# Gated retention block with rotary embedding, layer norms and gated feed-forward

A Trainium2 kernel in raw Bass, and a series of changes to it. Each change is traced through the code, then its result is given.

The kernel runs 128-token tiles through a software pipeline of slots, four tiles to a sequence; the first and last slots are unrolled in Python and the middle ones run in a `Fori` over sequences. PE projects, scores, recalls the running `state` and runs the feed-forward, with most fp32 operands split into high and low parts. ACT copies PSUM results and rounds high parts, DVE rotates, masks, gates and normalises, Pool forms low parts and inverse deviations, and SP moves data by DMA. Each `b_head` bank holds the scores of two heads in columns 0 to 255 and their outputs in columns 256 to 511. Semaphores that rise once per tile, such as `masked`, `o_done` and `y_ready`, order producers and consumers, often also between two instructions of one engine.

## The inputs

The reference program's inputs, by name, type and shape:

~~~text
L0_attn_x: float32 [8, 512, 256]
L0_attn_Wq: float32 [256, 256]
L0_attn_Wk: float32 [256, 256]
L0_attn_Wv: float32 [256, 512]
L0_attn_Wg: float32 [256, 512]
L0_attn_Wo: float32 [512, 256]
L0_attn_gn_weight: float32 [128]
L0_ffn_w_gate: int32 [768, 256]
L0_ffn_w_up: int32 [768, 256]
L0_ffn_w_down: int32 [256, 768]
~~~

## The kernel

This version passes the check below. Parts that the changes do not touch are left out, as marked.

~~~python
from contextlib import ExitStack
import numpy as np
import concourse.bass as bass
from concourse import mybir
F32 = mybir.dt.float32
F32R = mybir.dt.float32r
I32 = mybir.dt.int32
ALU = mybir.AluOpType
ACT = mybir.ActivationFunctionType
P = 128
D = 256
KD = D // P
H = 4
DK = 64
DV = 128
V = H * DV
HID = 768
HB = HID // P
SEQ = 512
TS = SEQ // P
EPS = 1e-5
ROPE_BASE = 10000.0
SCALE = float(np.float32(1.0 / 127.0))
X1T_LAG, DOWN_LAG = 3, 6
WARM_UP = 2
FFN_LAG = 4
# ... lines 27 to 37 left out
def build_block(nc, xT, x, w_proj, w_o, gn, w_ffn, rope, out):
    tokens = x.shape[0]
    NT = tokens // P
    NSEQ = NT // TS
    LAST = NT + DOWN_LAG + 1
    FIRST_LOOP = 2
    with ExitStack() as ctx:
        def sb(name, shape, dt=F32):
            return ctx.enter_context(nc.sbuf_tensor(name, shape, dt))
        def bank(name):
            return ctx.enter_context(nc.psum_tensor(name, [P, 512], F32))
        def sem(name):
            return ctx.enter_context(nc.semaphore(name))
# ... lines 51 to 56 left out
        NF = KD * 2 * HID + HB * D
        NFP = 6
# ... lines 59 to 72 left out
        def ffn_part(c):
            return slice(c * NF // NFP, (c + 1) * NF // NFP)
        def gate_up(w, k, kind, hb):
            at = (k * 2 + kind) * HID + hb * P
            return w[:, at:at + P]
        def down_w(w, hb):
            at = KD * 2 * HID + hb * D
            return w[:, at:at + D]
# ... lines 81 to 158 left out
        stored = [sem(f"stored{r}") for r in range(2)]
        def half(h):
            return slice((h % 2) * DK, (h % 2 + 1) * DK)
        def scores_of(h):
            return b_head[h % 2][:, (h // 2) * P:(h // 2 + 1) * P]
        def o_of(h):
            return b_head[h % 2][:, 256 + (h // 2) * DV:256 + (h // 2 + 1) * DV]
        def exists(n, lo=0):
            return not isinstance(n, int) or lo <= n < NT
        def is_slot(s, n):
            return isinstance(s, int) and s == n
        def ffn_slot(s):
            return not isinstance(s, int) or FFN_LAG <= s < NT + FFN_LAG
        def sparse(s):
            return isinstance(s, int) and 0 <= s < FFN_LAG
        def states_to(q, t):
            return 3 * q + min(t + 1, TS - 1)
        def row_bank(t, k):
            return b_rows[(5 * t + k) % 2]
        def walk_and_drain(eng, slot, drain):
# ... lines 179 to 185 left out
            drain()
        def back(q, t, lag):
            d = t - lag
            return q + d // TS, d % TS
        block = ctx.enter_context(nc.Block())
        @block.sync
        def _(sp):
            def load_xT(pair, ring):
                sp.dma_start(xT_raw[:, ring], xT[:, :, bass.ds(pair * 2 * P, 2 * P)]).then_inc(xT_in[ring], 16)
            def load_x(pair, ring):
                rows = x[bass.ds(pair * 2 * P, 2 * P), :].rearrange("(a p) d -> p a d", p=P)
                sp.dma_start(x_sb[:, 2 * ring:2 * ring + 2, :], rows).then_inc(x_in[ring], 16)
            def load_w_proj(c):
                for k in range(KD):
                    sp.dma_start(wp_raw[:, c, k], w_proj[:, c, k]).then_inc(wp_in[KD * c + k], 16)
            load_xT(0, 0)
            load_w_proj(0)
            load_w_proj(1)
            sp.dma_start(rope_sb[:, 0], rope[:, 0]).then_inc(rope_in[0], 16)
            load_w_proj(2)
            sp.dma_start(rope_sb[:, 1], rope[:, 1]).then_inc(rope_in[1], 16)
            load_xT(1, 1)
            sp.dma_start(wo_raw[:], w_o).then_inc(wo_in, 16)
            sp.dma_start(gn_sb[:], gn).then_inc(gn_in, 16)
            load_x(0, 0)
            sp.wait_ge(wp_split, 2 * KD)
            for k in range(KD):
                sp.wait_ge(wp_split_g[k], 1)
            for c in range(NFP):
                if c == 1:
                    sp.wait_ge(xT_split, 2)
                    load_xT(2, 0)
                if c == 2:
                    sp.dma_start(rope_sb[:, 2], rope[:, 2]).then_inc(rope_in[2], 16)
                sp.dma_start(wf_int[:, ffn_part(c)], w_ffn[:, ffn_part(c)]).then_inc(wf_in[c], 16)
            sp.dma_start(rope_sb[:, 3], rope[:, 3]).then_inc(rope_in[3], 16)
            load_x(1, 1)
            def slot(s, q, t):
                if t % 2 == 1 and not is_slot(s, 1):
                    ring = t // 2
                    pair = 2 * q + t // 2 + 2
                    if not isinstance(s, int) or 2 * pair < NT:
                        sp.wait_ge(xT_split, s + 1)
                        load_xT(pair, ring)
                m = s - 3
                if t % 2 == 0 and exists(m) and (not isinstance(s, int) or m + 4 < NT):
                    qm, tm = back(q, t, 3)
                    sp.wait_ge(z1_ready, m + 1)
                    load_x(2 * qm + tm // 2 + 2, tm // 2)
                n = s - DOWN_LAG - 1
                if exists(n):
                    tn = back(q, t, DOWN_LAG + 1)[1]
                    sp.wait_ge(x2_ready, n + 1)
                    sp.dma_start(out[bass.ds(n * P, P), :], x2[:, tn % 2, :]).then_inc(stored[tn % 2], 16)
            def drain():
                for s in range(NT, LAST):
                    slot(s, s // TS, s % TS)
                for r in range(2):
                    sp.wait_ge(stored[r], 16 * (NT // 2))
            walk_and_drain(sp, lambda s, q, t, ahead: slot(s, q, t), drain)
        @block.tensor
        def _(pe):
            def wait_bank(s, k, stages):
                n, banks = len(stages), 2 if len(stages) == len(row_stages) else 1
                for d in range(banks, 6 * n, banks):
# ... lines 251 to 253 left out
                    if exists(m):
                        pe.wait_ge(read, m + 1)
                        return
            row_stages = [(0, rot_parts), (0, v_copied), (0, g_gated), (2, z1_ready), (DOWN_LAG, z2_ready)]
            turn_stages = [(1, qkT_kept), (X1T_LAG, x1T_split), (2, yT_split)]
            def split_product(dst, stat, mov, begun=False, more=False):
                n = len(stat)
                for i in range(n):
                    (sh, sl), (mh, ml) = stat[i], mov[i]
                    passes = [(sh, mh), (sh, ml), (sl, mh)]
                    passes = [p for p in passes if p[0] is not None and p[1] is not None]
                    for j, (a, b) in enumerate(passes):
                        mm = pe.matmul(dst, a, b, start=(i == 0 and j == 0 and not begun),
                                       stop=(i == n - 1 and j == len(passes) - 1 and not more),
                                   skip_group_check=begun or more)
                return mm
            def turn_qk(s, q, t):
                n, tn = s - 1, back(q, t, 1)[1]
                if exists(n):
                    pe.wait_ge(rotated, n + 1)
                    wait_bank(s, 0, turn_stages)
                    for b in range(4):
                        mm = pe.transpose(b_turn[:, b * P:(b + 1) * P], qk[:, tn % 2, b * P:(b + 1) * P], ident[:])
                    mm.then_inc(qkT_done, 1)
            def project(s, q, t, c, done):
                if not exists(s):
                    return
                ring, at = (t // 2) % 2, (t % 2) * P
                stat = [(xT_hi[:, ring, k, at:at + P], xT_lo[:, ring, k, at:at + P]) for k in range(KD)]
                mov = [(wp_hi[:, c, k, :], wp_lo[:, c, k, :]) for k in range(KD)]
                if c == 0:
                    pe.wait_ge(xT_split, s + 1)
                wait_bank(s, c, row_stages)
                if is_slot(s, 0):
                    for k in range(KD):
                        if c < 2:
                            pe.wait_ge(wp_split, KD * c + k + 1)
                        else:
                            pe.wait_ge(wp_split_g[k], 1)
                        mm = split_product(row_bank(t, c)[:], stat[k:k + 1], mov[k:k + 1], k > 0, k < KD - 1)
                else:
                    mm = split_product(row_bank(t, c)[:], stat, mov)
                mm.then_inc(done, 1)
            def recall_and_score(s, q, t):
                n, (qn, tn) = s - 1, back(q, t, 1)
                if exists(n):
                    pe.wait_ge(qkT_kept, n + 1)
                    if exists(n - 1):
                        pe.wait_ge(masked, n)
                        pe.wait_ge(y_ready, n)
                    if tn > 0:
                        pe.wait_ge(state_kept, states_to(qn, tn - 1))
                        for h in range(H):
                            pe.matmul(o_of(h), qkT[half(h), h // 2], state[half(h), h // 2],
                                      start=h < 2, stop=False, skip_group_check=True)
                    for h in range(H):
                        mm = pe.matmul(scores_of(h), qkT[half(h), 2 + h // 2], qkT[half(h), h // 2],
                                       start=(tn == 0 and h < 2), stop=True, skip_group_check=True)
                    mm.then_inc(scores_done, 1)
            def turn_x1(s, q, t, free=None):
                n, tn = s - X1T_LAG, back(q, t, X1T_LAG)[1]
                if exists(n):
                    pe.wait_ge(x1_ready, n + 1)
                    if free:
                        pe.wait_ge(*free)
                    else:
                        wait_bank(s, 1, turn_stages)
                    for k in range(KD):
                        mm = pe.transpose(b_turn[:, k * P:(k + 1) * P], x1[:, tn, k * P:(k + 1) * P], ident[:])
                    mm.then_inc(x1T_done, 1)
            def retain(s, q, t):
                n, (qn, tn) = s - 1, back(q, t, 1)
                if not exists(n):
                    return
                pe.wait_ge(masked, n + 1)
                pe.wait_ge(v_copied, n + 1)
                for h in range(H):
                    mm = pe.matmul(o_of(h), attn[:, h, :], v_sb[:, tn % 2, h * DV:(h + 1) * DV],
                                   start=False, stop=True, skip_group_check=True)
                mm.then_inc(o_done, 1)
            def update_state(s, q, t):
                n, (qn, tn) = s - 1, back(q, t, 1)
                if exists(n) and tn < TS - 1:
                    if tn == 0 and exists(n - 2):
                        pe.wait_ge(state_kept, states_to(qn, tn) - 1)
                    pe.wait_ge(kv_split, states_to(qn, tn))
                    for pr in range(2):
                        cols, vals = slice(pr * P, (pr + 1) * P), slice(pr * 256, (pr + 1) * 256)
                        mm = split_product(b_state[:, vals], [(k_hi[:, cols], k_lo[:, cols])],
                                           [(v_hi[:, vals], v_lo[:, vals])], begun=(tn > 0 or pr > 0),
                                           more=(tn < TS - 2))
                    mm.then_inc(state_done, 1)
            def turn_y(s, q, t, free=None):
                n = s - 2
                if exists(n):
                    pe.wait_ge(y_ready, n + 1)
                    if free:
                        pe.wait_ge(*free)
                    else:
                        wait_bank(s, 2, turn_stages)
                    for h in range(H):
                        mm = pe.transpose(b_turn[:, h * P:(h + 1) * P], y[:, h * P:(h + 1) * P], ident[:])
                    mm.then_inc(yT_done, 1)
            def gate_up_block(s, q, t, j, wide):
                if not ffn_slot(s):
                    return
                f, ring = s - FFN_LAG, ((t - FFN_LAG) // 2) % 2
                hb, dst = 3 * (t % 2) + j, b_ffn[(3 * t + j) % 2]
                if j == 0:
                    pe.wait_ge(x1T_split, s - 2 if t % 2 == 0 else s - 3)
                if j == 2:
                    pe.wait_ge(h_ready[0], f + 1)
                elif exists(f - 1):
                    pe.wait_ge(h_ready[j + 1], f)
                mov = [(x1T_hi[:, ring, k, :], x1T_lo[:, ring, k, :]) for k in range(KD)]
                for kind in range(2):
                    stat = [(gate_up(wf_hi, k, kind, hb), gate_up(wf_lo, k, kind, hb) if wide else None)
                            for k in range(KD)]
                    mm = split_product(dst[:, kind * 256:(kind + 1) * 256], stat, mov)
                mm.then_inc(ffn_done[j], 1)
            def attention_out(s, q, t):
                n = s - 2
                if exists(n):
                    pe.wait_ge(yT_split, n + 1)
                    if is_slot(s, 2):
                        pe.wait_ge(wo_split, 1)
                    wait_bank(s, 3, row_stages)
                    stat = [(yT_hi[:, h * P:(h + 1) * P], yT_lo[:, h * P:(h + 1) * P]) for h in range(H)]
                    mov = [(wo_hi[:, h, :], wo_lo[:, h, :]) for h in range(H)]
                    split_product(row_bank(t, 3)[:, 0:D], stat, mov).then_inc(wo_done, 1)
            def down(s, q, t, wide, parts=(0, 1, 2)):
                n = s - DOWN_LAG
                if not exists(n):
                    return
                ring, at = ((t - DOWN_LAG) // 2) % 2, (t % 2) * P
                if 0 in parts:
                    wait_bank(s, 4, row_stages)
                for j in parts:
                    pe.wait_ge(h_split[j], s - FFN_LAG if t % 2 == 0 else s - FFN_LAG - 1)
                    stat = [(h_hi[:, ring, hb, at:at + P], h_lo[:, ring, hb, at:at + P]) for hb in (j, 3 + j)]
                    mov = [(down_w(wf_hi, hb), down_w(wf_lo, hb) if wide else None) for hb in (j, 3 + j)]
                    mm = split_product(row_bank(t, 4)[:, 0:D], stat, mov, j > 0, j < 2)
                if 2 in parts:
                    mm.then_inc(down_done, 1)
            def sum_wide():
                pe.wait_ge(low_squared, NFP)
                pe.matmul(b_ffn[0][:, 0:NFP], ones[:], wide_rows[:], start=True, stop=True).then_inc(wide_summed, 1)
            def first_half(s, q, t, wide):
                turn_qk(s, q, t)
                project(s, q, t, 0, qk_done)
                gate_up_block(s - 1, q, t - 1, 2, wide)
                project(s, q, t, 1, v_done)
                recall_and_score(s, q, t)
                turn_x1(s, q, t)
                project(s, q, t, 2, g_done)
                if is_slot(s, 2):
                    turn_y(s, q, t)
                retain(s, q, t)
                if is_slot(s, FFN_LAG):
                    sum_wide()
                if not is_slot(s, 2):
                    turn_y(s, q, t)
                update_state(s, q, t)
            def second_half(s, q, t, wide):
                gate_up_block(s, q, t, 0, wide)
                gate_up_block(s, q, t, 1, wide)
                attention_out(s, q, t)
                down(s, q, t, wide)
            def slot(s, q, t, wide):
                first_half(s, q, t, wide)
                second_half(s, q, t, wide)
            def last_slot(wide):
                s, q, t = NT - 1, NSEQ - 1, TS - 1
                first_half(s, q, t, wide)
                gate_up_block(s, q, t, 0, wide)
                turn_qk(NT, NSEQ, 0)
                attention_out(s, q, t)
                gate_up_block(s, q, t, 1, wide)
                down(s, q, t, wide, (0,))
                recall_and_score(NT, NSEQ, 0)
                down(s, q, t, wide, (1, 2))
                turn_y(NT, NSEQ, 0, free=(qkT_kept, NT))
                retain(NT, NSEQ, 0)
            def drain(wide):
                q = NSEQ
                at = lambda t: (NT + t, q, t)
                gate_up_block(*at(-1), 2, wide)
                turn_x1(*at(0), free=(yT_split, NT - 1))
                down(*at(0), wide, (0, 1))
                attention_out(*at(0))
                down(*at(0), wide, (2,))
                turn_y(*at(1), free=(x1T_split, NT - 2))
                gate_up_block(*at(0), 0, wide)
                gate_up_block(*at(0), 1, wide)
                attention_out(*at(1))
                gate_up_block(*at(0), 2, wide)
                gate_up_block(*at(1), 0, wide)
                turn_x1(*at(1), free=(yT_split, NT))
# ... lines 452 to 468 left out
                down(*at(5), wide, (2,))
            def rest(wide):
                second_half(FFN_LAG, FFN_LAG // TS, FFN_LAG % TS, wide)
                for s in range(FFN_LAG + 1, FIRST_LOOP * TS):
                    slot(s, s // TS, s % TS, wide)
                with pe.Fori(FIRST_LOOP, NSEQ - 1) as q:
                    for t in range(TS):
                        slot(TS * q + t, q, t, wide)
                for s in range(NT - TS, NT - 1):
                    slot(s, s // TS, s % TS, wide)
                last_slot(wide)
                drain(wide)
            pe.wait_ge(filled, 1)
            for _ in range(WARM_UP):
                pe.matmul(b_ffn[1][:], ones[:], attn[:].rearrange("p a b -> p (a b)"), start=True, stop=True)
            pe.wait_ge(consts, 1)
            for s in range(FFN_LAG):
                slot(s, s // TS, s % TS, False)
            first_half(FFN_LAG, FFN_LAG // TS, FFN_LAG % TS, False)
            pe.wait_ge(wide_known, 2)
            some_wide = pe.value_load(wide_flag[0:1, 0:1])
            with pe.If(some_wide == 0):
                rest(False)
            with pe.Else():
                rest(True)
        @block.scalar
        def _(act):
            def split_xT(s, q, t):
                ring, at = t // 2, (t % 2) * P
                act.wait_ge(xT_in[ring], 16 * (q + 1))
                if exists(s - 4):
                    act.wait_ge(g_done, s - 3)
                act.copy(xT_hi[:, ring, :, at:at + P], xT_raw[:, ring, :, at:at + P]).then_inc(xT_high, 1)
            def keep_qk(s, q, t):
                n = s - 1
                if exists(n):
                    act.wait_ge(qkT_done, n + 1)
                    if exists(n - 1):
                        act.wait_ge(o_done, n)
                    act.copy(qkT[:], b_turn[:].rearrange("p (b n) -> p b n", b=4)).then_inc(qkT_kept, 1)
            def keep_x1(s, q, t):
                n, tn = s - 4, back(q, t, 4)[1]
                if exists(n):
                    act.wait_ge(x1_ready, n + 1)
                    if is_slot(s, FFN_LAG):
                        act.wait_ge(low_squared, NFP - 2)
                    if exists(n - 4):
                        act.wait_ge(z2_ready, n - 3)
                    act.copy(x1_late[:, tn, :], x1[:, tn, :]).then_inc(x1_kept, 1)
            def copy_v(s, q, t):
                if exists(s):
                    act.wait_ge(v_done, s + 1)
                    if exists(s - 2):
                        act.wait_ge(o_done, s - 1)
                        act.wait_ge(kv_split, states_to(*back(q, t, 2)))
                    act.copy(v_sb[:, t % 2], row_bank(t, 1)[:]).then_inc(v_copied, 1)
            def split_kv(s, q, t):
                if exists(s) and t < TS - 1:
                    act.wait_ge(rotated, s + 1)
                    act.wait_ge(v_copied, s + 1)
                    if exists(s - 1):
                        act.wait_ge(state_done, states_to(*back(q, t, 1)))
                    act.copy(k_hi[:], qk[:, t % 2, 256:512])
                    act.copy(v_hi[:], v_sb[:, t % 2]).then_inc(kv_high, 1)
# ... lines 533 to 541 left out
            def gate_v(s, q, t):
                if exists(s):
                    act.wait_ge(g_done, s + 1)
                    if exists(s - 2):
                        act.wait_ge(y_ready, s - 1)
                    act.activation(g_sb[:, t % 2], row_bank(t, 2)[:], ACT.Silu).then_inc(g_gated, 1)
            def split_y(s, q, t):
                n = s - 2
                if exists(n):
                    act.wait_ge(yT_done, n + 1)
                    if exists(n - 1):
                        act.wait_ge(wo_done, n)
                    act.copy(yT_hi[:], b_turn[:]).then_inc(yT_high, 1)
            def mean_squares(s, q, t):
                n, tn = s - 1, back(q, t, 1)[1]
                if exists(n):
                    act.wait_ge(o_done, n + 1)
# ... lines 559 to 565 left out
            def keep_state(s, q, t):
                qn, tn = back(q, t, 1)
                if exists(s - 1) and tn < TS - 1:
                    act.wait_ge(state_done, states_to(qn, tn))
                    for a in range(2):
                        rows = slice(a * DK, (a + 1) * DK)
                        last = act.copy(state[rows], b_state[rows].rearrange(
                            "p (c n) -> p c n", c=2)[:, :, a * DV:(a + 1) * DV])
                    last.then_inc(state_kept, 1)
            def gate(s, t, j):
                if not ffn_slot(s):
# ... lines 577 to 584 left out
            def split_h(s, t, j):
                if not ffn_slot(s):
                    return
                hb, u, f = 3 * (t % 2) + j, (3 * t + j) % 2, s - FFN_LAG
                act.wait_ge(h_ready[j], f + 1)
                if exists(f - 4):
                    act.wait_ge(down_done, f - 2 if t % 2 == 0 else f - 3)
                act.copy(h_hi[:, ((t - FFN_LAG) // 2) % 2, hb], h_full[:, u]).then_inc(h_high[j], 1)
            def split_ffn(c):
                act.wait_ge(wf_in[c], 16)
                act.copy(wf_hi[:, ffn_part(c)], wf_int[:, ffn_part(c)]).then_inc(wf_high, 1)
            def sum_low_ffn(c):
                act.wait_ge(wf_split, c + 1)
                act.activation(wf_int[:, ffn_part(c)].bitcast(F32), wf_lo[:, ffn_part(c)].bitcast(F32), ACT.Square,
                               accum_out=wide_rows[:, c:c + 1]).then_inc(low_squared, 1)
            act.wait_ge(filled, 1)
            act.activation(silu_first[:], half_neg[:, 0:1], ACT.Silu)
# ... lines 602 to 607 left out
            def slot(s, q, t, ahead):
                keep_qk(s, q, t)
                if sparse(s - 1):
                    split_kv(s - 1, *back(q, t, 1))
                gate(s - 1, t - 1, 2)
                if ahead:
                    split_xT(s + 2, *back(q, t, -2))
                keep_x1(s, q, t)
                copy_v(s, q, t)
                if is_slot(s, 1) or is_slot(s, 2) or is_slot(s, 3):
                    split_ffn((0, 1, 4)[s - 1])
                split_h(s - 1, t - 1, 2)
                split_x1T(s, q, t)
                if is_slot(s, FFN_LAG):
                    sum_low_ffn(4)
                    sum_low_ffn(5)
                gate_v(s, q, t)
                if is_slot(s, 2) or is_slot(s, 3):
                    split_ffn(2 if s == 2 else 5)
                split_y(s, q, t)
                mean_squares(s, q, t)
                keep_state(s, q, t)
                if is_slot(s, 2):
                    split_ffn(3)
                    sum_low_ffn(0)
                if is_slot(s, 3):
                    for c in range(1, 4):
                        sum_low_ffn(c)
                gate(s, t, 0)
                if is_slot(s, NT - 1):
                    keep_qk(NT, NSEQ, 0)
                    split_h(s, t, 0)
                    gate(s, t, 1)
                else:
                    gate(s, t, 1)
                    split_h(s, t, 0)
                split_h(s, t, 1)
                if is_slot(s, NT - 1):
                    split_y(NT, NSEQ, 0)
                if not sparse(s):
                    split_kv(s, q, t)
# ... lines 649 to 679 left out
        def _(dve):
            def split_w_proj(c, k, signal):
                dve.wait_ge(wp_high, KD * c + k + 1)
                dve.tensor_tensor(wp_lo[:, c, k], wp_raw[:, c, k], wp_hi[:, c, k].bitcast(F32),
                                  ALU.subtract).then_inc(signal, 1)
            def halves(ap):
                return ap.rearrange("p (c e f) -> p c e f", e=2, f=DK // 2)
            def split_ffn(c):
                part = ffn_part(c)
                dve.wait_ge(wf_high, c + 1)
                dve.tensor_tensor(wf_lo[:, part], wf_int[:, part], wf_hi[:, part].bitcast(F32),
                                  ALU.subtract).then_inc(wf_split, 1)
            def split_wo():
                dve.wait_ge(wo_scaled, 1)
                dve.tensor_copy(wo_hi[:], wo_raw[:]).then_inc(wo_high, 1)
                dve.wait_ge(wo_high, 1)
                dve.tensor_tensor(wo_lo[:], wo_raw[:], wo_hi[:].bitcast(F32), ALU.subtract).then_inc(wo_split, 1)
            def tell_wide():
                dve.wait_ge(wide_summed, 1)
                dve.tensor_scalar(wide_rows[:], b_ffn[0][:, 0:NFP], 0.0, None, ALU.not_equal, ALU.add,
                                  accum_out=wide_parts[:]).then_inc(wide_known, 1)
                dve.wait_ge(wide_known, 1)
                dve.tensor_copy(wide_flag[:], wide_parts[:]).then_inc(wide_known, 1)
            def moments_2(n, tn, waited=False):
                if exists(n):
                    if not waited:
                        dve.wait_ge(z2_stats, n + 1)
                    dve.bn_aggr(mv2[:, tn % 2], st2[:, tn % 2]).then_inc(z2_moments, 1)
            def rotate_cos(s, q, t):
                n7 = s - DOWN_LAG - 1
                if exists(s):
                    dve.wait_ge(qk_done, s + 1)
                    if exists(n7):
                        dve.wait_ge(z2_stats, n7 + 1)
                    if isinstance(s, int) and s < TS:
                        dve.wait_ge(rope_in[s], 16)
                    if exists(s - 1):
                        dve.wait_ge(rotated, s)
                    both = rope_sb[:, t, 0].unsqueeze(2).broadcast_to((P, 2 * H, 2, DK // 2))
                    dve.tensor_tensor(halves(rot_c[:]), halves(row_bank(t, 0)[:]), both, ALU.mult)
            def rotate_sin(s, q, t):
                if exists(s):
                    src, sin = halves(row_bank(t, 0)[:]), rope_sb[:, t, 1]
                    for e in range(2):
                        last = dve.tensor_tensor(halves(rot_s[:])[:, :, e], src[:, :, 1 - e], sin, ALU.mult)
                    last.then_inc(rot_parts, 1)
            def rotate(s, q, t):
                if exists(s):
                    dve.wait_ge(rot_parts, s + 1)
                    if exists(s - 2):
                        dve.wait_ge(qkT_done, s - 1)
                        dve.wait_ge(kv_split, states_to(*back(q, t, 2)))
                    for e, sign in ((0, ALU.subtract), (1, ALU.add)):
                        last = dve.tensor_tensor(halves(qk[:, t % 2])[:, :, e], halves(rot_c[:])[:, :, e],
                                                 halves(rot_s[:])[:, :, e], sign)
                    last.then_inc(rotated, 1)
            def hidden(s, t, j):
                if not ffn_slot(s):
                    return
                u, f = (3 * t + j) % 2, s - FFN_LAG
                dve.wait_ge(silu_done[j], f + 1)
                if j == 2:
                    dve.wait_ge(h_split[0], f + 1)
                elif exists(f - 1):
                    dve.wait_ge(h_split[j + 1], f)
                dve.tensor_tensor(h_full[:, u], b_ffn[u][:, 256:512], act_g[:, u], ALU.mult).then_inc(h_ready[j], 1)
            def norm_1(s, q, t):
                n, tn = s - X1T_LAG, back(q, t, X1T_LAG)[1]
                if exists(n):
                    dve.wait_ge(z1_rstd, n + 1)
                    if exists(n - 4):
                        dve.wait_ge(x1_kept, n - 3)
                        dve.wait_ge(x1T_done, n - 3)
                    dve.tensor_scalar(x1[:, tn, :], z1[:], mv1[:, 0:1], rs1[:, 0:1], ALU.subtract,
                                      ALU.mult).then_inc(x1_ready, 1)
            def norm_2(s, q, t):
                n, (qn, tn) = s - DOWN_LAG - 1, back(q, t, DOWN_LAG + 1)
                r = tn % 2
                if exists(n):
                    dve.wait_ge(z2_rstd, n + 1)
                    if exists(n - 2):
                        dve.wait_ge(stored[r], 16 * (2 * qn + tn // 2))
                    dve.tensor_scalar(x2[:, r, :], z2[:, r, :], mv2[:, r, 0:1], rs2[:, r, 0:1], ALU.subtract,
                                      ALU.mult).then_inc(x2_ready, 1)
            def mask(s, q, t):
                n = s - 1
                if exists(n):
                    dve.wait_ge(scores_done, n + 1)
                    if is_slot(s, 1):
                        dve.wait_ge(consts, 1)
                    if exists(n - 1):
                        dve.wait_ge(o_done, n)
                    by_half = attn[:].rearrange("p (c a) n -> p a c n", a=2)
                    for a in range(2):
                        last = dve.tensor_tensor(by_half[:, a], b_head[a][:, 0:256].rearrange("p (c n) -> p c n", c=2),
                                                 causal[:].unsqueeze(1).broadcast_to((P, 2, P)), ALU.mult)
                    last.then_inc(masked, 1)
# ... lines 777 to 784 left out
            def split_y(s, q, t):
                n = s - 2
                if exists(n):
                    dve.wait_ge(yT_high, n + 1)
                    dve.tensor_tensor(yT_lo[:], b_turn[:], yT_hi[:].bitcast(F32), ALU.subtract).then_inc(yT_split, 1)
            def gated_output(s, q, t):
                n, tn = s - 1, back(q, t, 1)[1]
                if exists(n):
                    dve.wait_ge(rms_ready, n + 1)
                    dve.wait_ge(g_gated, n + 1)
                    if exists(n - 1):
                        dve.wait_ge(yT_done, n)
                    for h in range(H):
                        cols = slice(h * DV, (h + 1) * DV)
                        last = dve.scalar_tensor_tensor(y[:, cols], o_of(h), rms[:, tn % 2, h:h + 1],
                                                        g_sb[:, tn % 2, cols], ALU.mult, ALU.mult)
                    last.then_inc(y_ready, 1)
            def residual_1(s, q, t):
                n, (qn, tn) = s - 2, back(q, t, 2)
                if exists(n):
                    dve.wait_ge(wo_done, n + 1)
                    dve.wait_ge(x_in[tn // 2], 16 * (qn + 1))
                    if exists(n - 1):
                        dve.wait_ge(x1_ready, n)
                    dve.tensor_tensor(z1[:], row_bank(t, 3)[:, 0:D], x_sb[:, tn, :], ALU.add).then_inc(z1_ready, 1)
                    dve.wait_ge(z1_ready, n + 1)
                    dve.bn_stats(st1[:], z1[:]).then_inc(z1_stats, 1)
            def moments_1(n, waited=False):
                if exists(n):
                    if not waited:
                        dve.wait_ge(z1_stats, n + 1)
                    dve.bn_aggr(mv1[:], st1[:]).then_inc(z1_moments, 1)
            def residual_2(s, q, t):
                n, tn = s - DOWN_LAG, back(q, t, DOWN_LAG)[1]
                if exists(n):
                    dve.wait_ge(down_done, n + 1)
                    dve.wait_ge(x1_kept, n + 1)
                    if exists(n - 2):
                        dve.wait_ge(x2_ready, n - 1)
                    if exists(s - 2):
                        dve.wait_ge(z1_stats, s - 1)
                    dve.scalar_tensor_tensor(z2[:, tn % 2], row_bank(t, 4)[:, 0:D], SCALE * SCALE, x1_late[:, tn, :],
                                             ALU.mult, ALU.add).then_inc(z2_ready, 1)
            def stats_2(s, q, t):
                n, tn = s - DOWN_LAG, back(q, t, DOWN_LAG)[1]
                if exists(n):
                    dve.wait_ge(z2_ready, n + 1)
                    dve.bn_stats(st2[:, tn % 2], z2[:, tn % 2]).then_inc(z2_stats, 1)
            def early(s):
                return isinstance(s, int) and 1 <= s < FFN_LAG
            for c in range(2):
                for k in range(KD):
                    split_w_proj(c, k, wp_split)
            def slot(s, q, t):
                n2, n6, (q7, t7) = s - 2, s - DOWN_LAG, back(q, t, DOWN_LAG + 1)
                if early(s - 1):
                    gated_output(s - 1, *back(q, t, 1))
                rotate_cos(s, q, t)
                moments_2(n6 - 1, t7, waited=True)
                rotate_sin(s, q, t)
                if is_slot(s, 0):
                    split_w_proj(2, 1, wp_split_g[1])
                hidden(s - 1, t - 1, 2)
                norm_1(s, q, t)
                norm_2(s, q, t)
                mask(s, q, t)
                rotate(s, q, t)
                if is_slot(s, 1):
                    split_ffn(0)
                    split_wo()
                if is_slot(s, 2):
                    split_ffn(1)
                split_x1T(s, q, t)
                if is_slot(s, 3):
                    split_ffn(3)
                    split_ffn(4)
                if is_slot(s, FFN_LAG):
                    tell_wide()
                split_y(s, q, t)
                if is_slot(s, 2):
                    split_ffn(2)
                if is_slot(s, 3):
                    split_ffn(5)
                if is_slot(s, NT - 1):
                    hidden(s, t, 0)
                    gated_output(s, q, t)
                    residual_1(s, q, t)
                    hidden(s, t, 1)
                    mask(NT, NSEQ, 0)
                    split_y(NT, NSEQ, 0)
                else:
                    hidden(s, t, 0)
                    hidden(s, t, 1)
                    residual_1(s, q, t)
                    if not early(s):
                        gated_output(s, q, t)
                residual_2(s, q, t)
                moments_1(n2, waited=exists(n6))
                stats_2(s, q, t)
            def drain():
                at = lambda t: (NT + t, NSEQ, t)
                def sum_2(t):
                    residual_2(*at(t))
                    stats_2(*at(t))
                    moments_2(NT + t - DOWN_LAG, back(NSEQ, t, DOWN_LAG)[1])
                moments_2(NT - DOWN_LAG - 1, back(NSEQ, 0, DOWN_LAG + 1)[1])
                norm_1(*at(0))
                hidden(NT - 1, -1, 2)
                norm_2(*at(0))
                split_x1T(*at(0))
                gated_output(*at(0))
                residual_1(*at(0))
                moments_1(NT - 2)
# ... lines 898 to 930 left out
        def _(pool):
# ... lines 932 to 942 left out
            def split_xT(s, q, t):
                ring, at = t // 2, (t % 2) * P
                pool.wait_ge(xT_high, s + 1)
                pool.tensor_tensor(xT_lo[:, ring, :, at:at + P], xT_raw[:, ring, :, at:at + P],
                                   xT_hi[:, ring, :, at:at + P].bitcast(F32), ALU.subtract).then_inc(xT_split, 1)
            def split_h(s, t, j):
                if not ffn_slot(s):
                    return
                u, hb = (3 * t + j) % 2, 3 * (t % 2) + j
                ring = ((t - FFN_LAG) // 2) % 2
                pool.wait_ge(h_high[j], s - FFN_LAG + 1)
                pool.tensor_tensor(h_lo[:, ring, hb], h_full[:, u], h_hi[:, ring, hb].bitcast(F32),
                                   ALU.subtract).then_inc(h_split[j], 1)
            def split_kv(s, q, t):
                if exists(s) and t < TS - 1:
                    pool.wait_ge(kv_high, states_to(q, t))
                    pool.tensor_tensor(k_lo[:], qk[:, t % 2, 256:512], k_hi[:].bitcast(F32), ALU.subtract)
                    pool.tensor_tensor(v_lo[:], v_sb[:, t % 2], v_hi[:].bitcast(F32), ALU.subtract).then_inc(kv_split, 1)
# ... lines 961 to 969 left out
            def inv_std(n, moments, var, rstd, mv, ve, rs):
                if exists(n):
                    pool.wait_ge(moments, n + 1)
                    pool.tensor_tensor(ve, mv[:, 1:2], eps[:, 0:1], ALU.add).then_inc(var, 1)
                    pool.wait_ge(var, n + 1)
                    pool.tensor_tensor(rs, ve, half_neg[:, 0:1], ALU.pow).then_inc(rstd, 1)
            def inv_std_1(s, q, t):
                inv_std(s - 2, z1_moments, z1_var, z1_rstd, mv1[:], ve1[:], rs1[:])
            def inv_std_2(s, q, t):
                r = back(q, t, DOWN_LAG + 1)[1] % 2
                inv_std(s - DOWN_LAG - 1, z2_moments, z2_var, z2_rstd, mv2[:, r], ve2[:, r], rs2[:, r])
            def scale_wo():
                pool.wait_ge(wo_in, 16)
                pool.wait_ge(gn_in, 16)
                flat = wo_raw[:].rearrange("p h n -> p (h n)")
                pool.tensor_tensor(flat, flat, gn_sb[:, 0:1].broadcast_to((P, H * D)), ALU.mult).then_inc(wo_scaled, 1)
            split_xT(0, 0, 0)
            split_xT(1, 0, 1)
# ... lines 988 to 990 left out
            def slot(s, q, t, ahead):
                inv_std_2(s, q, t)
                if sparse(s - 1):
                    split_kv(s - 1, *back(q, t, 1))
                if ahead:
                    split_xT(s + 2, *back(q, t, -2))
                if is_slot(s, 0):
                    scale_wo()
                split_h(s - 1, t - 1, 2)
                rms_norm(s, q, t)
                split_h(s, t, 0)
                split_h(s, t, 1)
                if not sparse(s):
                    split_kv(s, q, t)
                inv_std_1(s, q, t)
# ... lines 1006 to 1031 left out
def kernel(L0_attn_x, L0_attn_Wq, L0_attn_Wk, L0_attn_Wv, L0_attn_Wg, L0_attn_Wo, L0_attn_gn_weight,
# ... lines 1033 to 1035 left out
    def laid(a):
        return np.ascontiguousarray(np.asarray(a))
# ... lines 1038 to 1052 left out
    args = [nc.dram_tensor(n, a.shape, mybir.dt.from_np(a.dtype), kind="ExternalInput").ap()
            for n, a in arrays.items()]
    out = nc.dram_tensor("out_0", x.shape, F32, kind="ExternalOutput").ap()
# ... lines 1056 to 1059 left out
~~~

## The check

Each version is built for the chip and then run in the instruction-level simulator with its race detector on. The run must end, and the outputs must be finite and agree with the reference within bounds. A version can fail by a data race (a PSUM bank conflict among them), a semaphore race, a deadlock, NaN or inf, wrong values, a read of memory that it has not written, or a refusal by the build. The simulator fills memory that was never written with NaN and refuses most reads of bytes that still belong to an earlier tile.

## Change 1, to the kernel above

~~~diff
--- before.py
+++ after.py
@@ -847,6 +847,8 @@
                 hidden(s - 1, t - 1, 2)
                 norm_1(s, q, t)
                 norm_2(s, q, t)
+                if early(s - 1):
+                    gated_output(s - 1, *back(q, t, 1))
                 mask(s, q, t)
                 rotate(s, q, t)
                 if is_slot(s, 1):
~~~

The change adds a second call of `gated_output(s - 1, ...)` under `early(s - 1)`, after `norm_2` in the `dve` `slot`, and keeps the existing call at the top. Two things are to be checked: whether `y_ready` rises exactly once per tile for every wait that counts on it, and whether `b_head` and `y` are free of conflicting accesses by other engines each time `gated_output` runs.

`gated_output` raises `y_ready` once, on the last of its four heads. `early(s - 1)` holds in slots 2, 3 and 4, so tiles 0, 1 and 2 now add two each. PE's `turn_y` for tile 1 waits for `y_ready` at 2, a count that tile 0 reaches alone. That fault needs the repeat's last head; another comes at its first.

In slot 2 both calls have `n` = 0 and write all of `y`. Between them DVE waits in `rotate_cos` for `qk_done` at 3, `rope_in[2]` and `rotated` at 2. PE raises `qk_done` ahead of its `y_ready` wait in `recall_and_score`. The repeat waits for `rms_ready` and `g_gated` at 1, already met, and skips `yT_done` because tile -1 does not exist.

So no semaphore orders the second write of head 0 behind the first, and issue order is not completion; the kernel itself uses `dve.wait_ge(rot_parts, s + 1)` on DVE's own work. The repeat also reads `o_of(h)` after `y_ready` at 1 has freed it for PE, but the two `y` writes conflict without PE.

Verdict: it fails with a data race.

Result: the version failed with a data race.

~~~text
RaceCondition: Single-core race (core 0)
WRITE(y) without proper synchronization with prior op WRITE(y) which is DVE instruction #21, but this WRITE is only synchronized with DVE instructions through #19.
Prior Instruction I-5147 : DVE TensorScalarPtr wait:S[g_gated]>=1 out=[dt.float32@y_set:[[512, 128], [1, 128]]] in=[dt.float32@b_head0_set+256:[[512, 128], [1, 128]], dt.float32@rms_set:[[8, 128], [1, 1]], dt.float32@g_sb_set:[[1024, 128], [1, 128]]] op0=AluOpType.mult reverse0=False op1=AluOpType.mult reverse1=False apply_transpose=False is_tensor_scalar_addr=False is_scalar_tensor_tensor=True is_tensor_tensor_scan=False negate_second_output=False 
[cut]
~~~

## Change 2, to the kernel above

~~~diff
--- before.py
+++ after.py
@@ -294,21 +294,16 @@
                 else:
                     mm = split_product(row_bank(t, c)[:], stat, mov)
                 mm.then_inc(done, 1)
-            def recall_and_score(s, q, t):
-                n, (qn, tn) = s - 1, back(q, t, 1)
+            def score(s, q, t):
+                n, tn = s - 1, back(q, t, 1)[1]
                 if exists(n):
                     pe.wait_ge(qkT_kept, n + 1)
                     if exists(n - 1):
                         pe.wait_ge(masked, n)
                         pe.wait_ge(y_ready, n)
-                    if tn > 0:
-                        pe.wait_ge(state_kept, states_to(qn, tn - 1))
-                        for h in range(H):
-                            pe.matmul(o_of(h), qkT[half(h), h // 2], state[half(h), h // 2],
-                                      start=h < 2, stop=False, skip_group_check=True)
                     for h in range(H):
                         mm = pe.matmul(scores_of(h), qkT[half(h), 2 + h // 2], qkT[half(h), h // 2],
-                                       start=(tn == 0 and h < 2), stop=True, skip_group_check=True)
+                                       start=True, stop=True)
                     mm.then_inc(scores_done, 1)
             def turn_x1(s, q, t, free=None):
                 n, tn = s - X1T_LAG, back(q, t, X1T_LAG)[1]
@@ -327,9 +322,14 @@
                     return
                 pe.wait_ge(masked, n + 1)
                 pe.wait_ge(v_copied, n + 1)
+                if tn > 0:
+                    pe.wait_ge(state_kept, states_to(qn, tn - 1))
+                    for h in range(H):
+                        pe.matmul(o_of(h), qkT[half(h), h // 2], state[half(h), h // 2],
+                                  start=h < 2, stop=False, skip_group_check=True)
                 for h in range(H):
                     mm = pe.matmul(o_of(h), attn[:, h, :], v_sb[:, tn % 2, h * DV:(h + 1) * DV],
-                                   start=False, stop=True, skip_group_check=True)
+                                   start=(tn == 0 and h < 2), stop=h >= 2, skip_group_check=True)
                 mm.then_inc(o_done, 1)
             def update_state(s, q, t):
                 n, (qn, tn) = s - 1, back(q, t, 1)
@@ -403,9 +403,9 @@
                 project(s, q, t, 0, qk_done)
                 gate_up_block(s - 1, q, t - 1, 2, wide)
                 project(s, q, t, 1, v_done)
-                recall_and_score(s, q, t)
+                score(s, q, t)
+                project(s, q, t, 2, g_done)
                 turn_x1(s, q, t)
-                project(s, q, t, 2, g_done)
                 if is_slot(s, 2):
                     turn_y(s, q, t)
                 retain(s, q, t)
@@ -430,7 +430,7 @@
                 attention_out(s, q, t)
                 gate_up_block(s, q, t, 1, wide)
                 down(s, q, t, wide, (0,))
-                recall_and_score(NT, NSEQ, 0)
+                score(NT, NSEQ, 0)
                 down(s, q, t, wide, (1, 2))
                 turn_y(NT, NSEQ, 0, free=(qkT_kept, NT))
                 retain(NT, NSEQ, 0)
@@ -487,10 +487,10 @@
             first_half(FFN_LAG, FFN_LAG // TS, FFN_LAG % TS, False)
             pe.wait_ge(wide_known, 2)
             some_wide = pe.value_load(wide_flag[0:1, 0:1])
-            with pe.If(some_wide == 0):
+            with pe.If(some_wide != 0):
+                rest(True)
+            with pe.Else():
                 rest(False)
-            with pe.Else():
-                rest(True)
         @block.scalar
         def _(act):
             def split_xT(s, q, t):
@@ -510,8 +510,6 @@
                 n, tn = s - 4, back(q, t, 4)[1]
                 if exists(n):
                     act.wait_ge(x1_ready, n + 1)
-                    if is_slot(s, FFN_LAG):
-                        act.wait_ge(low_squared, NFP - 2)
                     if exists(n - 4):
                         act.wait_ge(z2_ready, n - 3)
                     act.copy(x1_late[:, tn, :], x1[:, tn, :]).then_inc(x1_kept, 1)
@@ -705,21 +703,17 @@
                     if not waited:
                         dve.wait_ge(z2_stats, n + 1)
                     dve.bn_aggr(mv2[:, tn % 2], st2[:, tn % 2]).then_inc(z2_moments, 1)
-            def rotate_cos(s, q, t):
-                n7 = s - DOWN_LAG - 1
+            def rotate_parts(s, q, t):
                 if exists(s):
                     dve.wait_ge(qk_done, s + 1)
-                    if exists(n7):
-                        dve.wait_ge(z2_stats, n7 + 1)
                     if isinstance(s, int) and s < TS:
                         dve.wait_ge(rope_in[s], 16)
                     if exists(s - 1):
                         dve.wait_ge(rotated, s)
-                    both = rope_sb[:, t, 0].unsqueeze(2).broadcast_to((P, 2 * H, 2, DK // 2))
-                    dve.tensor_tensor(halves(rot_c[:]), halves(row_bank(t, 0)[:]), both, ALU.mult)
-            def rotate_sin(s, q, t):
-                if exists(s):
-                    src, sin = halves(row_bank(t, 0)[:]), rope_sb[:, t, 1]
+                    src = halves(row_bank(t, 0)[:])
+                    cos, sin = rope_sb[:, t, 0], rope_sb[:, t, 1]
+                    both = cos.unsqueeze(2).broadcast_to((P, 2 * H, 2, DK // 2))
+                    dve.tensor_tensor(halves(rot_c[:]), src, both, ALU.mult)
                     for e in range(2):
                         last = dve.tensor_tensor(halves(rot_s[:])[:, :, e], src[:, :, 1 - e], sin, ALU.mult)
                     last.then_inc(rot_parts, 1)
@@ -837,16 +831,15 @@
                     split_w_proj(c, k, wp_split)
             def slot(s, q, t):
                 n2, n6, (q7, t7) = s - 2, s - DOWN_LAG, back(q, t, DOWN_LAG + 1)
-                if early(s - 1):
-                    gated_output(s - 1, *back(q, t, 1))
-                rotate_cos(s, q, t)
-                moments_2(n6 - 1, t7, waited=True)
-                rotate_sin(s, q, t)
+                moments_2(n6 - 1, t7)
+                rotate_parts(s, q, t)
                 if is_slot(s, 0):
                     split_w_proj(2, 1, wp_split_g[1])
                 hidden(s - 1, t - 1, 2)
                 norm_1(s, q, t)
                 norm_2(s, q, t)
+                if early(s - 1):
+                    gated_output(s - 1, *back(q, t, 1))
                 mask(s, q, t)
                 rotate(s, q, t)
                 if is_slot(s, 1):
~~~

The change moves the recall matmuls into `retain`, reorders `project`, `turn_x1` and early `gated_output`, merges the rotation helpers, inverts the `some_wide` branch, and drops the `low_squared` wait in `keep_x1`. Two things are to be checked: whether `o_of(h)` sums the `state` and `attn` products under the new `start` flags, and whether `x1_late` is written only after earlier accesses to its bytes have finished.

`retain` waits for `masked` at `n + 1`, so the scores have been read. For `tn > 0` the recall of heads 0 and 1 starts each `b_head` bank, heads 2 and 3 find clear written bits and overwrite, and the `attn` matmuls add. For `tn == 0` `attn` starts the banks. The sum is right.

`low_squared` is raised by `sum_low_ffn`, which runs on ACT, and the deleted lines made ACT wait for four of these before its first copy into `x1_late`. `sum_low_ffn` touches `wf_lo`, which PE still needs, `wide_rows`, which `sum_wide` reads, and `wf_int`, whose weights are spent. The guard has an object only if `x1_late` lies over `wf_int`.

In slot 3 ACT issues `sum_low_ffn` for parts 1 to 3. In slot 4 the copy now waits only for `x1_ready` at 1, which no Square feeds, so its write is unordered against theirs: a race. By the Trainium skill's ScalarE page neighbours overlap by about 93 ns, and other ACT instructions lie between, so harm on a chip is unlikely, but the race detector asks for a semaphore.

Verdict: it fails with a data race.

Result: the version failed with a data race.

~~~text
RaceCondition: Single-core race (core 0)
WRITE(wf_int) without proper synchronization with prior op WRITE(wf_int) which is Activation instruction #60, but this WRITE is only synchronized with Activation instructions through #55.
Prior Instruction I-4253 : ACT Activation wait:S[wf_split]>=3 out=[dt.float32@wf_int_set+1536:[[4608, 128], [1, 768]], dt.float32@wide_rows_set+2:[[6, 128], [1, 1]]] in=[dt.float32@wf_lo_set+1536:[[4608, 128], [1, 768]], 0, 1, 0] func=ActivationFunctionType.Square  update:S[low_squared]++1
Current Instruction I-4263 : ACT TensorCopy wait:S[x1_ready]>=1 out=[dt.float32@wf_int_set+1536:[[4608, 128], [1, 256]]] in=[dt.float32@x1_set:[[1024, 128], [1, 256]]]  update:S[x1_kept]++1
~~~

## Change 3, to the kernel above

~~~diff
--- before.py
+++ after.py
@@ -327,9 +327,14 @@
                     return
                 pe.wait_ge(masked, n + 1)
                 pe.wait_ge(v_copied, n + 1)
+                if tn > 0:
+                    pe.wait_ge(state_kept, states_to(qn, tn - 1))
+                    for h in range(H):
+                        pe.matmul(o_of(h), qkT[half(h), h // 2], state[half(h), h // 2],
+                                  start=h < 2, stop=False, skip_group_check=True)
                 for h in range(H):
                     mm = pe.matmul(o_of(h), attn[:, h, :], v_sb[:, tn % 2, h * DV:(h + 1) * DV],
-                                   start=False, stop=True, skip_group_check=True)
+                                   start=(tn == 0 and h < 2), stop=h >= 2, skip_group_check=True)
                 mm.then_inc(o_done, 1)
             def update_state(s, q, t):
                 n, (qn, tn) = s - 1, back(q, t, 1)
~~~

The change repeats the recall matmuls in `retain` when `tn > 0`, leaves those in `recall_and_score`, and alters the `start` and `stop` flags of the `attn` matmuls. Two things are to be checked: whether `o_of(h)` holds the `state` product exactly once when `o_done` rises, and whether `state` and `qkT` still hold the values for tile `n` when `retain` reads them.

For `tn > 0`, `recall_and_score` leaves the `state` product in `o_of(h)`, and `retain` writes it again with `start=h < 2`. Heads 0 and 1 open `b_head[0]` and `b_head[1]`. By the Trainium skill's PSUM page a starting matmul clears the written bits of its whole 2 KiB bank, so heads 0 and 1 overwrite, heads 2 and 3 find clear bits and overwrite too, and the `attn` matmuls add. For `tn == 0` `attn` itself starts both banks. `pe.wait_ge(masked, n + 1)` stands before all this, so the scores have been read. The product is there once.

`keep_state` rewrites `state` for tile `n` after `state_done` reaches `states_to(qn, tn)`, an increment of `update_state`, which PE issues behind `retain`; matmuls complete in program order. `keep_qk` for tile `n + 1` waits for `o_done` at `n + 1`, raised by the last matmul of `retain`. The repeated `state_kept` wait asks for a count that `recall_and_score` already met, so both operands are intact and no new circle of waits arises.

Verdict: it passes the check.

Result: the version passed the check.

## Change 4, on top of change 3

~~~diff
--- before.py
+++ after.py
@@ -294,21 +294,16 @@
                 else:
                     mm = split_product(row_bank(t, c)[:], stat, mov)
                 mm.then_inc(done, 1)
-            def recall_and_score(s, q, t):
-                n, (qn, tn) = s - 1, back(q, t, 1)
+            def score(s, q, t):
+                n, tn = s - 1, back(q, t, 1)[1]
                 if exists(n):
                     pe.wait_ge(qkT_kept, n + 1)
                     if exists(n - 1):
                         pe.wait_ge(masked, n)
                         pe.wait_ge(y_ready, n)
-                    if tn > 0:
-                        pe.wait_ge(state_kept, states_to(qn, tn - 1))
-                        for h in range(H):
-                            pe.matmul(o_of(h), qkT[half(h), h // 2], state[half(h), h // 2],
-                                      start=h < 2, stop=False, skip_group_check=True)
                     for h in range(H):
                         mm = pe.matmul(scores_of(h), qkT[half(h), 2 + h // 2], qkT[half(h), h // 2],
-                                       start=(tn == 0 and h < 2), stop=True, skip_group_check=True)
+                                       start=True, stop=True)
                     mm.then_inc(scores_done, 1)
             def turn_x1(s, q, t, free=None):
                 n, tn = s - X1T_LAG, back(q, t, X1T_LAG)[1]
@@ -408,9 +403,9 @@
                 project(s, q, t, 0, qk_done)
                 gate_up_block(s - 1, q, t - 1, 2, wide)
                 project(s, q, t, 1, v_done)
-                recall_and_score(s, q, t)
+                score(s, q, t)
+                project(s, q, t, 2, g_done)
                 turn_x1(s, q, t)
-                project(s, q, t, 2, g_done)
                 if is_slot(s, 2):
                     turn_y(s, q, t)
                 retain(s, q, t)
@@ -435,7 +430,7 @@
                 attention_out(s, q, t)
                 gate_up_block(s, q, t, 1, wide)
                 down(s, q, t, wide, (0,))
-                recall_and_score(NT, NSEQ, 0)
+                score(NT, NSEQ, 0)
                 down(s, q, t, wide, (1, 2))
                 turn_y(NT, NSEQ, 0, free=(qkT_kept, NT))
                 retain(NT, NSEQ, 0)
@@ -842,8 +837,6 @@
                     split_w_proj(c, k, wp_split)
             def slot(s, q, t):
                 n2, n6, (q7, t7) = s - 2, s - DOWN_LAG, back(q, t, DOWN_LAG + 1)
-                if early(s - 1):
-                    gated_output(s - 1, *back(q, t, 1))
                 rotate_cos(s, q, t)
                 moments_2(n6 - 1, t7, waited=True)
                 rotate_sin(s, q, t)
@@ -852,6 +845,8 @@
                 hidden(s - 1, t - 1, 2)
                 norm_1(s, q, t)
                 norm_2(s, q, t)
+                if early(s - 1):
+                    gated_output(s - 1, *back(q, t, 1))
                 mask(s, q, t)
                 rotate(s, q, t)
                 if is_slot(s, 1):
~~~

The change replaces `recall_and_score` by `score`, whose matmuls all use `start=True`, puts `project(s, q, t, 2, g_done)` before `turn_x1`, and moves the early `gated_output` after `norm_2`. Two things are to be checked: whether every `start=True` in `b_head` leaves all values still needed there intact, and whether the waits before the moved `gated_output` can be met without its own `y_ready` increment.

`score` waits for `masked` and `y_ready` at `n`, so the scores and outputs of tile `n - 1` have been read. A start clears written bits and leaves data: head 2 writes columns 128 to 255 of `b_head[0]`, and head 0's scores in columns 0 to 127 stay for `mask`. After `masked` at `n + 1`, `retain` starts both banks itself, with recall for `tn > 0` and with `attn` for `tn == 0`. Nothing needed is lost.

In slots 2, 3 and 4 the moved call handles tile `s - 2` and lifts `y_ready` to `s - 1`. Before it DVE waits for `qk_done` at `s + 1` and `z1_rstd` at `s - 2`. PE reaches that projection after slot `s - 1`, where `score` and `turn_y` ask for `y_ready` at `s - 2`, met one DVE slot earlier; `z1_rstd` concerns tile `s - 3`. The call's own `rms_ready`, `g_gated` and `yT_done` come from PE work through slot `s - 1`. In slot `s`, `score`, `turn_y` and ACT's `gate_v` need `s - 1`; DVE waits on none of these before the call, and `mask`, which waits for `score`, follows it.

Verdict: it passes the check.

Result: the version passed the check.

## Change 5, on top of change 4

~~~diff
--- before.py
+++ after.py
@@ -487,10 +487,10 @@
             first_half(FFN_LAG, FFN_LAG // TS, FFN_LAG % TS, False)
             pe.wait_ge(wide_known, 2)
             some_wide = pe.value_load(wide_flag[0:1, 0:1])
-            with pe.If(some_wide == 0):
+            with pe.If(some_wide != 0):
+                rest(True)
+            with pe.Else():
                 rest(False)
-            with pe.Else():
-                rest(True)
         @block.scalar
         def _(act):
             def split_xT(s, q, t):
@@ -705,21 +705,17 @@
                     if not waited:
                         dve.wait_ge(z2_stats, n + 1)
                     dve.bn_aggr(mv2[:, tn % 2], st2[:, tn % 2]).then_inc(z2_moments, 1)
-            def rotate_cos(s, q, t):
-                n7 = s - DOWN_LAG - 1
+            def rotate_parts(s, q, t):
                 if exists(s):
                     dve.wait_ge(qk_done, s + 1)
-                    if exists(n7):
-                        dve.wait_ge(z2_stats, n7 + 1)
                     if isinstance(s, int) and s < TS:
                         dve.wait_ge(rope_in[s], 16)
                     if exists(s - 1):
                         dve.wait_ge(rotated, s)
-                    both = rope_sb[:, t, 0].unsqueeze(2).broadcast_to((P, 2 * H, 2, DK // 2))
-                    dve.tensor_tensor(halves(rot_c[:]), halves(row_bank(t, 0)[:]), both, ALU.mult)
-            def rotate_sin(s, q, t):
-                if exists(s):
-                    src, sin = halves(row_bank(t, 0)[:]), rope_sb[:, t, 1]
+                    src = halves(row_bank(t, 0)[:])
+                    cos, sin = rope_sb[:, t, 0], rope_sb[:, t, 1]
+                    both = cos.unsqueeze(2).broadcast_to((P, 2 * H, 2, DK // 2))
+                    dve.tensor_tensor(halves(rot_c[:]), src, both, ALU.mult)
                     for e in range(2):
                         last = dve.tensor_tensor(halves(rot_s[:])[:, :, e], src[:, :, 1 - e], sin, ALU.mult)
                     last.then_inc(rot_parts, 1)
@@ -837,9 +833,8 @@
                     split_w_proj(c, k, wp_split)
             def slot(s, q, t):
                 n2, n6, (q7, t7) = s - 2, s - DOWN_LAG, back(q, t, DOWN_LAG + 1)
-                rotate_cos(s, q, t)
-                moments_2(n6 - 1, t7, waited=True)
-                rotate_sin(s, q, t)
+                moments_2(n6 - 1, t7)
+                rotate_parts(s, q, t)
                 if is_slot(s, 0):
                     split_w_proj(2, 1, wp_split_g[1])
                 hidden(s - 1, t - 1, 2)
~~~

The change merges `rotate_cos` and `rotate_sin` into `rotate_parts`, runs `moments_2` before it with its own `z2_stats` wait, and swaps the arms of the `some_wide` branch with the condition inverted. Two things are to be checked: whether `moments_2` reads `st2` only after `z2_stats` has reached that tile's count, and whether `rest(True)` runs exactly when `wide_flag` is nonzero.

`moments_2(n6 - 1, t7)` leaves `waited` false, so it runs `dve.wait_ge(z2_stats, n + 1)` with `n` = `s - 7`, a count of `s - 6`. `stats_2` in slot `s - 1` handles tile `s - 7`, raises exactly that count and stands earlier on the same queue, so the wait can be met; both index the same half of `st2`. The half of `mv2` it overwrites served tile `s - 9`, whose `norm_2` raised `x2_ready` to `s - 8`; `residual_2` in slot `s - 1` waited for that count. `rotate_parts` drops the `z2_stats` wait, yet its own buffers `rot_c` and `rot_s` are guarded by `rotated` at `s`, which stays.

`tell_wide` raises `wide_known` twice, the second time on the copy into `wide_flag`, and PE waits for 2 before `value_load`. Earlier a zero chose `rest(False)` and all else `rest(True)`. Now `some_wide != 0` chooses `rest(True)` and the `Else` arm holds `rest(False)`. The conditions are complements of one loaded value, so each value takes the same arm and every count within it is unchanged.

Verdict: it passes the check.

Result: the version passed the check.

## Change 6, on top of change 4

~~~diff
--- before.py
+++ after.py
@@ -322,14 +322,9 @@
                     return
                 pe.wait_ge(masked, n + 1)
                 pe.wait_ge(v_copied, n + 1)
-                if tn > 0:
-                    pe.wait_ge(state_kept, states_to(qn, tn - 1))
-                    for h in range(H):
-                        pe.matmul(o_of(h), qkT[half(h), h // 2], state[half(h), h // 2],
-                                  start=h < 2, stop=False, skip_group_check=True)
                 for h in range(H):
                     mm = pe.matmul(o_of(h), attn[:, h, :], v_sb[:, tn % 2, h * DV:(h + 1) * DV],
-                                   start=(tn == 0 and h < 2), stop=h >= 2, skip_group_check=True)
+                                   start=False, stop=True, skip_group_check=True)
                 mm.then_inc(o_done, 1)
             def update_state(s, q, t):
                 n, (qn, tn) = s - 1, back(q, t, 1)
@@ -487,10 +482,10 @@
             first_half(FFN_LAG, FFN_LAG // TS, FFN_LAG % TS, False)
             pe.wait_ge(wide_known, 2)
             some_wide = pe.value_load(wide_flag[0:1, 0:1])
-            with pe.If(some_wide == 0):
+            with pe.If(some_wide != 0):
+                rest(True)
+            with pe.Else():
                 rest(False)
-            with pe.Else():
-                rest(True)
         @block.scalar
         def _(act):
             def split_xT(s, q, t):
~~~

The change removes the recall matmuls from `retain`, gives its `attn` matmuls `start=False, stop=True`, and swaps the arms of the `some_wide` branch with the condition inverted. Two things are to be checked: whether `o_of(h)` includes the product of `qkT` and `state` at `o_done` when `tn > 0`, and whether the flags set by `score` leave `o_of(h)` ready for matmuls with `start=False`.

In the version it starts from, `score` multiplies two parts of `qkT` and never touches `state`; the loop in `retain` is the place where PE reads `state`. The diff deletes that loop. `update_state` and `keep_state` still build and store `state`, but no printed matmul consumes it. At `o_done`, `o_of(h)` holds `attn[:, h, :]` times `v_sb`, the share of the tile's own 128 tokens. A sequence has `TS` = 4 tiles. Tile 0 has no past, so it is complete; tiles 1, 2 and 3 lose everything that earlier tiles contributed. `gated_output` carries this into `y`, `attention_out` and `z1`.

All four scores start, heads 0 and 2 in `b_head[0]` and heads 1 and 3 in `b_head[1]`. By the Trainium skill's PSUM page each start clears the bits of the whole 2 KiB bank, columns 256 to 511 included. The `attn` matmuls with `start=False` therefore overwrite, and no stale sum is added. The flags are clean and the inverted branch selects the same arms, but three tiles in four come out without their recall term.

Verdict: it gives wrong values.

Result: the version gave wrong values.

~~~text
output 0 (8, 512, 256): relative error 8.262e-02 (under 2e-2 is asked for); farthest at (4, 278, 225): 0.9848346710205078 for 0.029644113034009933
~~~

## Change 7, on top of change 4

~~~diff
--- before.py
+++ after.py
@@ -322,14 +322,9 @@
                     return
                 pe.wait_ge(masked, n + 1)
                 pe.wait_ge(v_copied, n + 1)
-                if tn > 0:
-                    pe.wait_ge(state_kept, states_to(qn, tn - 1))
-                    for h in range(H):
-                        pe.matmul(o_of(h), qkT[half(h), h // 2], state[half(h), h // 2],
-                                  start=h < 2, stop=False, skip_group_check=True)
                 for h in range(H):
                     mm = pe.matmul(o_of(h), attn[:, h, :], v_sb[:, tn % 2, h * DV:(h + 1) * DV],
-                                   start=(tn == 0 and h < 2), stop=h >= 2, skip_group_check=True)
+                                   start=False, stop=True, skip_group_check=True)
                 mm.then_inc(o_done, 1)
             def update_state(s, q, t):
                 n, (qn, tn) = s - 1, back(q, t, 1)
@@ -487,10 +482,10 @@
             first_half(FFN_LAG, FFN_LAG // TS, FFN_LAG % TS, False)
             pe.wait_ge(wide_known, 2)
             some_wide = pe.value_load(wide_flag[0:1, 0:1])
-            with pe.If(some_wide == 0):
+            with pe.If(some_wide != 0):
+                rest(True)
+            with pe.Else():
                 rest(False)
-            with pe.Else():
-                rest(True)
         @block.scalar
         def _(act):
             def split_xT(s, q, t):
@@ -510,8 +505,6 @@
                 n, tn = s - 4, back(q, t, 4)[1]
                 if exists(n):
                     act.wait_ge(x1_ready, n + 1)
-                    if is_slot(s, FFN_LAG):
-                        act.wait_ge(low_squared, NFP - 2)
                     if exists(n - 4):
                         act.wait_ge(z2_ready, n - 3)
                     act.copy(x1_late[:, tn, :], x1[:, tn, :]).then_inc(x1_kept, 1)
@@ -705,21 +698,17 @@
                     if not waited:
                         dve.wait_ge(z2_stats, n + 1)
                     dve.bn_aggr(mv2[:, tn % 2], st2[:, tn % 2]).then_inc(z2_moments, 1)
-            def rotate_cos(s, q, t):
-                n7 = s - DOWN_LAG - 1
+            def rotate_parts(s, q, t):
                 if exists(s):
                     dve.wait_ge(qk_done, s + 1)
-                    if exists(n7):
-                        dve.wait_ge(z2_stats, n7 + 1)
                     if isinstance(s, int) and s < TS:
                         dve.wait_ge(rope_in[s], 16)
                     if exists(s - 1):
                         dve.wait_ge(rotated, s)
-                    both = rope_sb[:, t, 0].unsqueeze(2).broadcast_to((P, 2 * H, 2, DK // 2))
-                    dve.tensor_tensor(halves(rot_c[:]), halves(row_bank(t, 0)[:]), both, ALU.mult)
-            def rotate_sin(s, q, t):
-                if exists(s):
-                    src, sin = halves(row_bank(t, 0)[:]), rope_sb[:, t, 1]
+                    src = halves(row_bank(t, 0)[:])
+                    cos, sin = rope_sb[:, t, 0], rope_sb[:, t, 1]
+                    both = cos.unsqueeze(2).broadcast_to((P, 2 * H, 2, DK // 2))
+                    dve.tensor_tensor(halves(rot_c[:]), src, both, ALU.mult)
                     for e in range(2):
                         last = dve.tensor_tensor(halves(rot_s[:])[:, :, e], src[:, :, 1 - e], sin, ALU.mult)
                     last.then_inc(rot_parts, 1)
@@ -837,9 +826,8 @@
                     split_w_proj(c, k, wp_split)
             def slot(s, q, t):
                 n2, n6, (q7, t7) = s - 2, s - DOWN_LAG, back(q, t, DOWN_LAG + 1)
-                rotate_cos(s, q, t)
-                moments_2(n6 - 1, t7, waited=True)
-                rotate_sin(s, q, t)
+                moments_2(n6 - 1, t7)
+                rotate_parts(s, q, t)
                 if is_slot(s, 0):
                     split_w_proj(2, 1, wp_split_g[1])
                 hidden(s - 1, t - 1, 2)
~~~

The change removes the recall matmuls and `start` from `retain`, drops the `low_squared` wait in `keep_x1`, merges the rotation helpers behind `moments_2`, and inverts the `some_wide` branch with its arms swapped. Two things are to be checked: whether `x1_late` is written only after earlier accesses to its bytes have finished, and whether `o_of(h)` includes the `state` product at `o_done` when `tn > 0`.

The deleted lines made ACT, in slot 4, wait for `low_squared` at `NFP - 2` = 4 before the first copy into `x1_late`. Those four increments are ACT's own, from `sum_low_ffn(0)` in slot 2 and parts 1 to 3 in slot 3. Each Square reads `wf_lo`, which PE still needs, writes a column of `wide_rows`, which `sum_wide` needs, and overwrites a part of `wf_int`, whose weights are spent. A self-wait before a copy that only reads `x1` points to `x1_late` lying over `wf_int`.

Now the copy waits for `x1_ready` at 1 alone, since `exists(n - 4)` is false. That count comes from `norm_1` and carries no Square, and `sum_wide`, which asks for 6, stands later. Issue order on ACT is not completion, so the copy's write races with the write of a Square issued in slot 3.

`retain` lost its recall loop and `score` has none, so for `tn > 0` `o_of(h)` lacks the `state` product: wrong values, a second fault. It shows only when outputs are compared at the end, whereas the race arises in slot 4.

Verdict: it fails with a data race.

Result: the version failed with a data race.

~~~text
RaceCondition: Single-core race (core 0)
WRITE(wf_int) without proper synchronization with prior op WRITE(wf_int) which is Activation instruction #60, but this WRITE is only synchronized with Activation instructions through #55.
Prior Instruction I-4136 : ACT Activation wait:S[wf_split]>=3 out=[dt.float32@wf_int_set+1536:[[4608, 128], [1, 768]], dt.float32@wide_rows_set+2:[[6, 128], [1, 1]]] in=[dt.float32@wf_lo_set+1536:[[4608, 128], [1, 768]], 0, 1, 0] func=ActivationFunctionType.Square  update:S[low_squared]++1
Current Instruction I-4146 : ACT TensorCopy wait:S[x1_ready]>=1 out=[dt.float32@wf_int_set+1536:[[4608, 128], [1, 256]]] in=[dt.float32@x1_set:[[1024, 128], [1, 256]]]  update:S[x1_kept]++1
~~~
